# A change to a kernel

A Trainium2 kernel in raw Bass for eight cores. Each change is traced through the code before it is run; then its result is given, and at the end why.

## The inputs

From the reference program:

~~~python
kernel_name = 'mk_sandwich_d1_jaxref_2048_9138f5'
~~~

The reference program's inputs, by name, type and shape, before any split over the cores:

~~~text
L0_attn_hidden_states: float32 [4, 2048, 2048]
L0_attn_wq_a: float32 [2048, 64]
L0_attn_q_a_norm_w: float32 [64]
L0_attn_wq_b: float32 [64, 2048]
L0_attn_wkv_a: float32 [2048, 128]
L0_attn_kv_a_norm_w: float32 [64]
L0_attn_wkv_b: float32 [64, 2048]
L0_attn_wo: float32 [1024, 2048]
L0_ffn_W: float32 [2048, 2048]
L0_ffn_b: float32 [2048]
L0_ffn_lora_A: float32 [8, 16, 2048]
L0_ffn_lora_B: float32 [8, 2048, 16]
L0_ffn_gate_w: float32 [8, 2048]
L0_ffn_gate_b: float32 [8]
~~~

## The kernel

This version passes the check below. Parts that the changes do not touch are left out, as marked.

~~~python
import contextlib
import math
import numpy as np
import concourse.bass as bass
import concourse.mybir as mybir
from concourse.bass_utils import run_bass_kernel_spmd
F32 = mybir.dt.float32
BF16 = mybir.dt.bfloat16
AF = mybir.ActivationFunctionType
ALU = mybir.AluOpType
AX = mybir.AxisListType
D = 2048
SEQ = 2048
NB = 4
NH = 16
RT_F = 16
RT_O = 8
NQ = 1024
NE = 6
LAG = 3
NX = 5
SCALE = 128.0 ** -0.5
EPS_LN = 1e-5
EPS_RMS = 1e-6
GR = 4
NXT = 6
X_USES = []
for _rt in range(RT_F):
    if _rt >= GR and _rt % GR == 2:
        X_USES.append(("R", _rt // GR - 1))
    if _rt >= GR and _rt % GR == 3:
        X_USES += [("V", GR * (_rt // GR - 1) + i, half) for i in (0, 1) for half in (0, 1)]
    if _rt >= 2 * GR and _rt % GR == 0:
        X_USES += [("V", GR * (_rt // GR - 2) + i, half) for i in (2, 3) for half in (0, 1)]
X_USES += [("V", RT_F - 2 * GR + i, half) for i in (2, 3) for half in (0, 1)]
X_USES.append(("R", RT_F // GR - 1))
N_XA = len(X_USES)
X_USES += [("V", RT_F - GR + i, half) for i in range(GR) for half in (0, 1)]
X_AT = {use: k for k, use in enumerate(X_USES)}
def _yarn_cos_sin(seq_len=SEQ, dim=64):
    ROPE_BASE, FACTOR = 10000.0, 40.0
    BETA_FAST, BETA_SLOW = 32.0, 1.0
    ORIG_MAX, MSCALE = 4096, 0.707
    def mscale(scale, m=1.0):
        if scale <= 1:
            return 1.0
        return 0.1 * m * math.log(scale) + 1.0
    exponents = np.arange(0, dim, 2, dtype=np.float64) / dim
    freq_extra = 1.0 / ROPE_BASE ** exponents
    freq_inter = 1.0 / (FACTOR * ROPE_BASE ** exponents)
    def corr_dim(num_rot):
        return dim * math.log(ORIG_MAX / (num_rot * 2 * math.pi)) / (2 * math.log(ROPE_BASE))
# ... lines 53 to 67 left out
_PERM = np.arange(64).reshape(32, 2).T.reshape(64).copy()
_PERM_ROT = _PERM[(np.arange(64) + 32) % 64].copy()
class Ev:
    def __init__(self, st, nc, name):
        self.sem = st.enter_context(nc.semaphore(name))
        self.n = 0
    def after(self, inst):
        inst.then_inc(self.sem, 1)
        self.n += 1
        return self.n
class Stretch:
    def __init__(self, nc, at, end):
        self.nc, self.at, self.end = nc, at, end
    def take(self, name, shape, dt=BF16):
        size = int(np.prod(shape[1:])) * (4 if dt == F32 else 2)
        t = self.nc.alloc_sbuf_tensor_at(name, shape, dt, offset=self.at)
        self.at += -(-size // 32) * 32
        assert self.at <= self.end, (name, self.at, self.end)
        return t
SB_LO, SB_HI = 16512, 229344
def build_full():
    nc = bass.Bass("TRN2", target_bir_lowering=False)
    def din(name, shape):
        return nc.dram_tensor(name, shape, F32, kind="ExternalInput").ap()
# ... lines 92 to 108 left out
    out_d = nc.dram_tensor("out", [NQ, D], F32, kind="ExternalOutput").ap()
    with contextlib.ExitStack() as ST:
        E = ST.enter_context
        def sem(name):
            return E(nc.semaphore(name))
        always = Stretch(nc, SB_LO, SB_HI)
        ident_b = always.take("ident_b", [128, 128])
        ones_b = always.take("ones_b", [128, 128])
        ones_f = always.take("ones_f", [128, 1])
# ... lines 118 to 134 left out
        QX = [amem.take(f"QX{i}", [128, NQ]) for i in range(2)]
# ... lines 136 to 139 left out
        u_s = amem.take("u_s", [64, 512], F32)
        t_s = amem.take("t_s", [64, 512], F32)
        wmem = Stretch(nc, amem.at, SB_HI)
        d0 = wmem.at
        woL = [wmem.take(f"woL{p}", [128, NQ]) for p in range(8)]
        wo_b = wmem.take("wo_b", [128, 8 * D])
        Wt_sb = [wmem.take(f"Wt{t}", [128, D]) for t in range(RT_F)]
        agw_b = wmem.take("agw_b", [128, RT_F * 136])
        bcat_b = wmem.take("bcat_b", [128, D])
        one = Stretch(nc, d0, SB_HI)
        wkvbv_b = one.take("wkvbv_b", [64, NH * 64])
        sq = one.take("sq", [128, 512], F32)
        rs = one.take("rs", [128, 512], F32)
        blk_f = one.take("blk_f", [128, 128], F32)
        wqnt_b = one.take("wqnt_b", [64, NH * 64])
        wknt_b = one.take("wknt_b", [64, NH * 64])
        wqkva_b = one.take("wqkva_b", [128, RT_F * 256])
        st6 = [one.take(f"st6{i}", [128, 24], F32) for i in range(2)]
        mv = [one.take(f"mv{i}", [128, 2], F32) for i in range(2)]
        rstd = [one.take(f"rstd{i}", [128, 1], F32) for i in range(2)]
        xtmp = [one.take(f"xtmp{i}", [128, D], F32) for i in range(NXT)]
        lnb = [one.take(f"lnb{i}", [128, D]) for i in range(3)]
        slab = [one.take(f"slab{i}", [128, RT_F * 512]) for i in range(2)]
        two = Stretch(nc, a0, b0)
        xr = [two.take(f"xr{i}", [128, D], F32) for i in range(2)]
        three = Stretch(nc, b0, d0)
        xr += [three.take(f"xr{i}", [128, D], F32) for i in range(2, NX)]
        ln2b = [three.take(f"ln2b{i}", [128, D]) for i in range(2)]
        lnT2 = [three.take(f"lnT2_{i}", [128, D]) for i in range(2)]
        st6b = [three.take(f"st6b{i}", [128, 24], F32) for i in range(2)]
        st6c = [three.take(f"st6c{i}", [128, 24], F32) for i in range(2)]
        st6f = [three.take(f"st6f{i}", [128, 24], F32) for i in range(2)]
        mvb = [three.take(f"mvb{i}", [128, 2], F32) for i in range(2)]
        mvc = [three.take(f"mvc{i}", [128, 2], F32) for i in range(2)]
        mvf = [three.take(f"mvf{i}", [128, 2], F32) for i in range(2)]
        rstdb = [three.take(f"rstdb{i}", [128, 1], F32) for i in range(2)]
        rstdc = [three.take(f"rstdc{i}", [128, 1], F32) for i in range(2)]
        rstdf = [three.take(f"rstdf{i}", [128, 1], F32) for i in range(2)]
        nbw = three.take("nbw", [128, RT_O], F32)
        nbf = [three.take(f"nbf{i}", [128, 1], F32) for i in range(2)]
        nbo = [three.take(f"nbo{i}", [128, 1], F32) for i in range(2)]
# ... lines 181 to 192 left out
        psP = [PS1.enter_context(nc.psum_tensor(f"psP{i}", [128, 1024], F32)) for i in range(2)]
        psA = PS1.enter_context(nc.psum_tensor("psA", [128, 512], F32))
        psB = PS1.enter_context(nc.psum_tensor("psB", [128, 512], F32))
        psX = [PS1.enter_context(nc.psum_tensor(f"psX{i}", [128, 512], F32)) for i in range(2)]
        PS1.close()
        PS2 = contextlib.ExitStack()
        psS = [PS2.enter_context(nc.psum_tensor(f"psS{i}", [128, 1024], F32)) for i in range(2)]
        psO = [PS2.enter_context(nc.psum_tensor(f"psO{i}", [128, 512], F32)) for i in range(3)]
        psPr = PS2.enter_context(nc.psum_tensor("psPr", [128, 512], F32))
        PS2.close()
        psW = E(nc.psum_tensor("psW", [128, 2048], F32))
        psF = E(nc.psum_tensor("psF", [128, 2048], F32))
        d_small, d_rope, d_wq = sem("d_small"), sem("d_rope"), sem("d_wq")
        d_wqk, d_wkvbv, d_ident = sem("d_wqk"), sem("d_wkvbv"), sem("d_ident")
        d_rows, d_wqkva = sem("d_rows"), sem("d_wqkva")
        d_x = [sem(f"d_x{i}") for i in range(NXT)]
        d_wo, d_agw, d_bcat = sem("d_wo"), sem("d_agw"), sem("d_bcat")
        d_wt = [sem(f"d_wt{t}") for t in range(RT_F)]
        d_xr = [sem(f"d_xr{i}") for i in range(NX)]
        d_out = [sem(f"d_out{i}") for i in range(NX)]
        d_last = sem("d_last")
        p_eps, p_V1, p_blk = sem("p_eps"), sem("p_V1"), sem("p_blk")
        v_wq, v_stat, x_ln = sem("v_wq"), sem("v_stat"), sem("x_ln")
        a_lnrs, a_rstd, a_sq, a_lns, a_rs = sem("a_lnrs"), sem("a_rstd"), sem("a_sq"), sem("a_lns"), sem("a_rs")
        t_T, a_slab = sem("t_T"), sem("a_slab")
        t_PA, t_PB, t_X, x_X = sem("t_PA"), sem("t_PB"), sem("t_X"), sem("x_X")
        v_kp, v_ct, v_VL = sem("v_kp"), sem("v_ct"), sem("v_VL")
        p_row = sem("p_row")
        t_wqk, v_wqk, p_one, v_den = sem("t_wqk"), sem("v_wqk"), sem("p_one"), sem("v_den")
        v_den0 = sem("v_den0")
        t_S, t_O, t_Qa, t_Qb = sem("t_S"), sem("t_O"), sem("t_Qa"), sem("t_Qb")
        t_den, t_BC, a_exp = sem("t_den"), sem("t_BC"), sem("a_exp")
        v_qa, v_qx, v_oev, v_rec, v_wol = sem("v_qa"), sem("v_qx"), sem("v_oev"), sem("v_rec"), sem("v_wol")
        t_W, v_mvb, a_rb, v_x1 = sem("t_W"), sem("v_mvb"), sem("a_rb"), sem("v_x1")
        v_mvc, a_rc, v_ln2 = sem("v_mvc"), sem("a_rc"), sem("v_ln2")
        t_T2, a_T2, t_A, a_A = sem("t_T2"), sem("a_T2"), sem("t_A"), sem("a_A")
        v_e2, a_e2, v_xaw, t_XT, a_xaT = sem("v_e2"), sem("a_e2"), sem("v_xaw"), sem("t_XT"), sem("a_xaT")
        t_F, v_mvf, a_rf, v_nbo, v_y, a_out = sem("t_F"), sem("v_mvf"), sem("a_rf"), sem("v_nbo"), sem("v_y"), sem("a_out")
        vs = Ev(ST, nc, "v_self")
        as_ = Ev(ST, nc, "a_self")
        blk = E(nc.Block())
        @blk.sync
        def _sync(sp):
            for dst, src in ((qnw_b, qnw_d), (kvnw_b, kvnw_d), (gateb_b, gateb_d)):
                sp.dma_start(out=dst[:, :], in_=src[:, :]).then_inc(d_small, 16)
            for rt in range(RT_F):
                if rt >= NXT:
                    sp.wait_ge(x_ln, rt - NXT + 1)
                sp.dma_start(out=xtmp[rt % NXT][:, :],
                             in_=x_full[rt * 128:(rt + 1) * 128, :]).then_inc(d_x[rt % NXT], 16)
            sp.wait_ge(v_qx, 2 * NH)
            for q in range(NX):
                if q == 2:
                    sp.wait_ge(t_S, NH * RT_F)
                    sp.wait_ge(t_O, 2 * NH)
                sp.dma_start(out=xr[q][:, :],
                             in_=x_full[q * 128:(q + 1) * 128, :]).then_inc(d_xr[q], 16)
            for q in range(RT_O - 1):
                sp.wait_ge(a_out, q + 1)
                sp.dma_start(out=out_d[q * 128:(q + 1) * 128, :],
                             in_=xr[q % NX][:, :]).then_inc(d_out[q % NX], 16)
                if q + NX < RT_O:
                    sp.wait_ge(d_out[q % NX], 16 * (q // NX + 1))
                    sp.dma_start(out=xr[q % NX][:, :],
                                 in_=x_full[(q + NX) * 128:(q + NX + 1) * 128, :]).then_inc(d_xr[q % NX], 16)
            for c in range(4):
                sp.wait_ge(a_out, RT_O + c)
                sp.dma_start(out=out_d[(RT_O - 1) * 128:RT_O * 128, c * 512:(c + 1) * 512],
                             in_=xr[(RT_O - 1) % NX][:, c * 512:(c + 1) * 512]).then_inc(d_last, 16)
            for i in range(NX):
                sp.wait_ge(d_out[i], 16 * len(range(i, RT_O - 1, NX)))
            sp.wait_ge(d_last, 64)
        @blk.gpsimd
        def _pool(pl):
            pl.dma_start(out=ident_b[:, :], in_=ident_d[:, :]).then_inc(d_ident, 16)
            pl.dma_start(out=wqkva_b[:, :].rearrange("p (t c) -> p t c", c=256),
                         in_=wqkva_d.rearrange("(t p) c -> p t c", p=128)).then_inc(d_wqkva, 16)
# ... lines 270 to 290 left out
            pl.memset(wqbaug_b[0:64, NH * 192:], 0.0).then_inc(p_one, 1)
            pl.wait_ge(p_one, 4)
            for rt in range(RT_F):
                pl.memset(Vsb[rt][:, :].rearrange("p (h c) -> p h c", c=65)[:, :, 64:65],
                          1.0).then_inc(p_V1, 1)
            pl.memset(ones_b[:, :], 1.0).then_inc(p_row, 1)
            pl.memset(brow_b[:, :], 0.0).then_inc(p_row, 1)
            pl.wait_ge(p_row, 2)
            pl.dma_start(out=brow_b[0:1, :], in_=brow_d[:, :]).then_inc(d_rows, 16)
            pl.wait_ge(t_PB, RT_F // GR)
            pl.dma_start(out=wo_b[:, :].rearrange("p (t c) -> p t c", c=D),
                         in_=wo_d.rearrange("(t p) c -> p t c", p=128)).then_inc(d_wo, 16)
            for t in range(RT_F):
                pl.dma_start(out=Wt_sb[t][:, :],
                             in_=wt_d[t * 128:(t + 1) * 128, :]).then_inc(d_wt[t], 16)
            pl.dma_start(out=agw_b[:, :].rearrange("p (t c) -> p t c", c=136),
                         in_=agw_d.rearrange("(t p) c -> p t c", p=128)).then_inc(d_agw, 16)
            pl.dma_start(out=bcat_b[:, :], in_=bcat_d[:, :]).then_inc(d_bcat, 16)
        @blk.tensor
        def _tensor(te):
            def transposes(rt):
                te.wait_ge(x_ln, rt + 1)
                for half in range(2):
                    if rt >= 1:
                        te.wait_ge(a_slab, 2 * (rt - 1) + half + 1)
                    for t in range(8):
                        tt = half * 8 + t
                        mm = te.matmul(psP[half][:, t * 128:(t + 1) * 128],
                                       lnb[rt % 3][:, tt * 128:(tt + 1) * 128], ident_b[:, :],
                                       start=True, stop=True)
                    mm.then_inc(t_T, 1)
            def project(g):
                if g == 0:
                    te.wait_ge(d_wqkva, 16)
                te.wait_ge(a_slab, 2 * GR * (g + 1))
                if g >= 1:
                    te.wait_ge(a_sq, g)
                    te.wait_ge(v_ct, g)
                for ps, c, done in ((psA, 0, t_PA), (psB, 128, t_PB)):
                    for t in range(RT_F):
                        mm = te.matmul(ps[:, :], wqkva_b[:, t * 256 + c:t * 256 + c + 128],
                                       slab[g % 2][:, t * 512:(t + 1) * 512], start=(t == 0),
                                       stop=(t == RT_F - 1), skip_group_check=True)
                    mm.then_inc(done, 1)
            def wait_x(k):
                if 2 <= k < N_XA + 2:
                    te.wait_ge(x_X, k - 1)
                elif k >= N_XA + 2:
                    te.wait_ge(v_VL, k - 1 - N_XA)
            def squares(g):
                k = X_AT["R", g]
                if g == 0:
                    te.wait_ge(p_blk, 3)
                te.wait_ge(a_sq, g + 1)
                wait_x(k)
                te.matmul(psX[k % 2][:, :], blk_f[:, :], sq[:, :], start=True,
                          stop=True).then_inc(t_X, 1)
            def values(rt):
                if rt == 0:
                    te.wait_ge(d_wkvbv, 16)
                te.wait_ge(v_ct, rt // GR + 1)
                for half in range(2):
                    k = X_AT["V", rt, half]
                    wait_x(k)
                    te.matmul(psX[k % 2][:, :], cT[0:64, rt * 128:(rt + 1) * 128],
                              wkvbv_b[:, half * 512:(half + 1) * 512], start=True,
                              stop=True).then_inc(t_X, 1)
            def merge_qk():
                te.wait_ge(d_wqk, 32)
                for h in range(NH):
                    mm = te.matmul(psP[0][0:64, h * 64:(h + 1) * 64], wqnt_b[:, h * 64:(h + 1) * 64],
                                   wknt_b[:, h * 64:(h + 1) * 64], start=True, stop=True)
                mm.then_inc(t_wqk, 1)
            te.wait_ge(d_ident, 16)
            for rt in range(RT_F):
                transposes(rt)
                if rt >= 2 * GR and rt % GR == 0:
                    values(rt - 2 * GR + 2)
                    values(rt - 2 * GR + 3)
                if rt >= GR and rt % GR == 0:
                    project(rt // GR - 1)
                if rt >= GR and rt % GR == 2:
                    squares(rt // GR - 1)
                if rt >= GR and rt % GR == 3:
                    values(rt // GR * GR - GR)
                    values(rt // GR * GR - GR + 1)
            values(RT_F - GR - 2)
            values(RT_F - GR - 1)
            te.wait_ge(a_slab, 2 * RT_F)
            merge_qk()
            te.wait_ge(v_wq, 1)
            te.wait_ge(v_wqk, 1)
            te.wait_ge(p_one, 4)
            te.wait_ge(v_ct, RT_O // GR)
            for c in range(2):
                te.matmul(psP[c][:, 0:512], wqbaug_b[:, 0:128], rqT[:, c * 512:(c + 1) * 512],
                          start=True, stop=True).then_inc(t_Qa, 1)
                te.matmul(psP[c][:, 512:1024], wqbaug_b[:, 128:256], rqT[:, c * 512:(c + 1) * 512],
                          start=True, stop=True).then_inc(t_Qb, 1)
            project(RT_F // GR - 1)
            squares(RT_F // GR - 1)
            def query_a(h, c):
                mm = te.matmul(psPr[:, :], wqbaug_b[:, h * 192:h * 192 + 128],
                               rqT[:, c * 512:(c + 1) * 512], start=True, stop=True)
                if c == 1:
                    mm._wait_ge(v_qx, 2 * h + 1)
                elif h == 1:
                    mm._wait_ge(v_VL, 2 * GR)
                elif h >= 3:
                    mm._wait_ge(v_wol, 2 * (h - 2))
                elif h == 2:
                    mm._wait_ge(v_qx, 4)
                mm.then_inc(t_Qa, 1)
            def query_b(h, c):
                te.matmul(psPr[:, :], wqbaug_b[:, h * 192 + 128:h * 192 + 256],
                          rqT[:, c * 512:(c + 1) * 512], start=True,
                          stop=True).then_inc(t_Qb, 1)._wait_ge(v_qa, 2 * h + c + 1)
            def den_flip(h):
                te.wait_ge(v_den, 2 * h + 2)
                if h + 2 < NH:
                    te.wait_ge(v_qx, 2 * (h + 2) + 2)
                else:
                    te.wait_ge(v_wol, 2 * h)
                for c in range(8):
                    mm = te.matmul(psPr[:, c:c + 1], den_b[:, c * 128:(c + 1) * 128],
                                   ones_f[:, 0:1], start=True, stop=True)
                mm.then_inc(t_den, 1)
            def rec_spread(h, half):
                if half == 0:
                    te.wait_ge(v_rec, h + 1)
                else:
                    te.wait_ge(v_wol, 2 * h + 1)
                for c in range(4):
                    mm = te.matmul(psPr[:, c * 128:(c + 1) * 128],
                                   bass.AP(recT_b, 4 * half + c, [[8, 128], [0, 128]]),
                                   ident_b[:, :], start=True, stop=True)
                mm.then_inc(t_BC, 1)
            def scores(g):
                h, kt = divmod(g, RT_F)
                if kt == 0:
                    te.wait_ge(v_qx, 2 * h + 2)
                for c in range(2):
                    mm = te.matmul(psS[g % 2][:, c * 512:(c + 1) * 512],
                                   cT[:, kt * 128:(kt + 1) * 128],
                                   QX[h % 2][:, c * 512:(c + 1) * 512], start=True, stop=True)
                    if c == 0 and g >= 2:
                        mm._wait_ge(a_exp, g - 1)
                mm.then_inc(t_S, 1)
            def attend(g):
                h, kt = divmod(g, RT_F)
                for c in range(2):
                    i = 2 * h + c
                    mm = te.matmul(psO[i % 3][0:65, :], Vsb[kt][:, h * 65:(h + 1) * 65],
                                   eS[g % NE][:, c * 512:(c + 1) * 512], start=(kt == 0),
                                   stop=(kt == RT_F - 1), skip_group_check=True)
                    if kt == 0 and i >= 3:
                        mm._wait_ge(v_oev, i - 2)
                    if kt == RT_F - 1:
                        mm.then_inc(t_O, 1)
# ... lines 450 to 454 left out
            for g in range(NH * RT_F):
                h, kt = divmod(g, RT_F)
                scores(g)
                if g >= LAG:
                    attend(g - LAG)
                if h == 0 and kt in (0, 2, 3, 5):
                    values(RT_F - GR + (0, 2, 3, 5).index(kt))
                if h == 0 and kt == 11:
                    te.wait_ge(v_VL, 2 * GR)
                if h + 1 < NH:
# ... lines 465 to 482 left out
            def project_part(q, ps, c, pairs):
                for p in pairs:
                    mm = te.matmul(ps[:, c * 512:(c + 1) * 512], woL[p][:, q * 128:(q + 1) * 128],
                                   wo_b[:, p * D + c * 512:p * D + (c + 1) * 512],
                                   start=(p == 0), stop=(p == 7), skip_group_check=True)
                return mm
            def project_out(q, ps):
                for c in range(4):
                    project_part(q, ps, c, range(8)).then_inc(t_W, 1)
            def flip2(q):
                te.wait_ge(v_ln2, q + 1)
                te.wait_ge(v_x1, q + 1)
                for bi in range(4):
                    for t in range(4):
                        tt = bi * 4 + t
                        mm = te.matmul(psW[:, tt * 128:(tt + 1) * 128],
                                       ln2b[q % 2][:, tt * 128:(tt + 1) * 128], ident_b[:, :],
                                       start=True, stop=True)
                    mm.then_inc(t_T2, 1)
            def gate(q):
                for t in range(RT_F):
                    if t % 4 == 0:
                        te.wait_ge(a_T2, 4 * q + t // 4 + 1)
                    mm = te.matmul(psW[:, 0:136], lnT2[q % 2][:, t * 128:(t + 1) * 128],
                                   agw_b[:, t * 136:(t + 1) * 136], start=(t == 0),
                                   stop=(t == RT_F - 1), skip_group_check=True)
                mm.then_inc(t_A, 1)
            def feed(q, c):
                for t in range(RT_F):
                    if q == 0 and c == 0:
                        te.wait_ge(d_wt[t], 16)
                    te.matmul(psF[:, c * 512:(c + 1) * 512], lnT2[q % 2][:, t * 128:(t + 1) * 128],
                              Wt_sb[t][:, c * 512:(c + 1) * 512], start=(t == 0), stop=False,
                              skip_group_check=True)
            def flip_xa(q):
                te.wait_ge(v_xaw, q + 1)
                te.matmul(psF[:, 1536:1664], xaw[q % 2][:, :], ident_b[:, :], start=True,
                          stop=True).then_inc(t_XT, 1)
            def feed_end(q, c):
                te.matmul(psF[:, c * 512:(c + 1) * 512], xaT[q % 2][:, :],
                          bcat_b[:, c * 512:(c + 1) * 512], start=False, stop=False,
                          skip_group_check=True)
                te.matmul(psF[:, c * 512:(c + 1) * 512], ones_b[:, :],
                          brow_b[:, c * 512:(c + 1) * 512], start=False, stop=True,
                          skip_group_check=True).then_inc(t_F, 1)
            te.wait_ge(d_wo, 16)
            te.wait_ge(v_wol, 2 * (NH - 2))
# ... lines 530 to 559 left out
                    flip2(q + 1)
                feed(q, 3)
                feed_end(q, 3)
                if q + 1 < RT_O:
                    gate(q + 1)
                if q + 2 < RT_O:
                    te.wait_ge(a_A, q + 2)
                    project_out(q + 2, psW)
        @blk.scalar
        def _scalar(ac):
            def inv_std(rt):
                i2 = rt % 2
                ac.wait_ge(v_stat, rt + 1)
                if rt >= 2:
                    ac.wait_ge(x_ln, rt - 1)
                ac.activation(rstd[i2][:, :], mv[i2][:, 1:2], AF.Ln,
                              bias=eps_b[:, 0:1]).then_inc(a_lnrs, 1)
                ac.wait_ge(a_lnrs, rt + 1)
                ac.activation(rstd[i2][:, :], rstd[i2][:, :], AF.Exp,
                              scale=-0.5).then_inc(a_rstd, 1)
            def slab_out(rt):
                for half in range(2):
                    ac.wait_ge(t_T, 2 * rt + half + 1)
                    if rt >= 2 * GR and half == 0:
                        ac.wait_ge(t_PB, rt // GR - 1)
                    ac.activation(
                        slab[rt // GR % 2][:, :].rearrange("p (t r) -> p t r", r=512)[
                            :, half * 8:(half + 1) * 8, rt % GR * 128:(rt % GR + 1) * 128],
                        psP[half][:, :].rearrange("p (t r) -> p t r", r=128),
                        AF.Identity).then_inc(a_slab, 1)
            def square(g):
                own = g < RT_O // GR
                ac.wait_ge(t_PA, g + 1)
                if g >= 1:
                    ac.wait_ge(t_X, X_AT["R", g - 1] + 1)
                mm = ac.activation(sq[0:64, :], psA[0:64, :], AF.Square)
                if own:
                    ac.wait_ge(t_PB, g + 1)
                    mm = ac.activation(sq[64:128, :], psB[0:64, :], AF.Square)
                mm.then_inc(a_sq, 1)
            def inv_rms(g):
                k = X_AT["R", g]
                n = 128 if g < RT_O // GR else 64
                ac.wait_ge(t_X, k + 1)
                if g >= 1:
                    ac.wait_ge(v_ct, g)
                ac.activation(rs[0:n, :], psX[k % 2][0:n, :], AF.Ln, scale=1.0 / 64.0,
                              bias=eps_r[0:n, 0:1]).then_inc(x_X, 1)
                ac.wait_ge(x_X, k + 1)
                ac.activation(rs[0:n, :], rs[0:n, :], AF.Exp, scale=-0.5).then_inc(a_rs, 1)
            def values_out(rt):
                for half in range(2):
                    k = X_AT["V", rt, half]
                    ac.wait_ge(t_X, k + 1)
                    ac.activation(
                        Vsb[rt][:, half * 520:(half + 1) * 520].rearrange("p (h c) -> p h c", c=65)[:, :, 0:64],
                        psX[k % 2][:, :].rearrange("p (h c) -> p h c", c=64),
                        AF.Identity).then_inc(x_X, 1)
            ac.wait_ge(p_eps, 2)
            inv_std(0)
            for rt in range(RT_F):
                if rt + 1 < RT_F:
                    inv_std(rt + 1)
                if rt >= GR and rt % GR == 1:
                    square(rt // GR - 1)
                slab_out(rt)
                if rt >= 2 * GR and rt % GR == 0:
                    values_out(rt - 2 * GR + 2)
                    values_out(rt - 2 * GR + 3)
                if rt >= GR and rt % GR == 2:
                    inv_rms(rt // GR - 1)
                if rt >= GR and rt % GR == 3:
                    values_out(rt // GR * GR - GR)
                    values_out(rt // GR * GR - GR + 1)
            values_out(RT_F - GR - 2)
            values_out(RT_F - GR - 1)
            square(RT_F // GR - 1)
            inv_rms(RT_F // GR - 1)
            for g in range(NH * RT_F):
                ac.activation(eS[g % NE][:, :], psS[g % 2][:, :], AF.Exp,
                              scale=SCALE).then_inc(a_exp, 1)._wait_ge(t_S, g + 1)
            def rsd(dst, mvt):
                n = as_.after(ac.activation(dst[:, :], mvt[:, 1:2], AF.Ln, bias=eps_b[:, 0:1]))
                ac.wait_ge(as_.sem, n)
                return ac.activation(dst[:, :], dst[:, :], AF.Exp, scale=-0.5)
            def rs_wo(q):
                ac.wait_ge(v_mvb, q + 1)
                rsd(rstdb[q % 2], mvb[q % 2]).then_inc(a_rb, 1)
            def rs_ln2(q):
                ac.wait_ge(v_mvc, q + 1)
                rsd(rstdc[q % 2], mvc[q % 2]).then_inc(a_rc, 1)
            def rs_ff(q):
                ac.wait_ge(v_mvf, q + 1)
                rsd(rstdf[q % 2], mvf[q % 2]).then_inc(a_rf, 1)
            def flip2_out(q):
                if q >= 2:
                    ac.wait_ge(t_F, 4 * (q - 1))
                for bi in range(4):
                    ac.wait_ge(t_T2, 4 * q + bi + 1)
                    ac.activation(lnT2[q % 2][:, bi * 512:(bi + 1) * 512],
                                  psW[:, bi * 512:(bi + 1) * 512], AF.Identity).then_inc(a_T2, 1)
            def gate_out(q):
                ac.wait_ge(t_A, q + 1)
                if q >= 2:
                    ac.wait_ge(v_xaw, q - 1)
                ac.activation(a_sb[q % 2][:, :], psW[:, 0:136], AF.Identity).then_inc(a_A, 1)
            def gate_exp(q):
                ac.wait_ge(v_e2, q + 1)
                ac.activation(e2s[:, :], e2s[:, :], AF.Exp).then_inc(a_e2, 1)
            def xa_out(q):
                ac.wait_ge(t_XT, q + 1)
                if q >= 2:
                    ac.wait_ge(t_F, 4 * (q - 1))
                ac.activation(xaT[q % 2][:, :], psF[:, 1536:1664], AF.Identity).then_inc(a_xaT, 1)
            def shift_out(q):
                ac.wait_ge(v_nbo, q + 1)
                for c in range(4 if q == RT_O - 1 else 1):
                    cols = slice(c * 512, (c + 1) * 512) if q == RT_O - 1 else slice(0, D)
                    ac.wait_ge(v_y, q + 1 + c)
                    ac.activation(xr[q % NX][:, cols], xr[q % NX][:, cols], AF.Identity,
                                  bias=nbo[q % 2][:, 0:1]).then_inc(a_out, 1)
            rs_wo(0)
            rs_ln2(0)
# ... lines 683 to 696 left out
                    rs_wo(q + 2)
                if q + 1 < RT_O:
                    xa_out(q + 1)
                if q + 2 < RT_O:
                    rs_ln2(q + 2)
                    flip2_out(q + 2)
                    gate_out(q + 2)
        @blk.vector
        def _vector(ve):
            def ln_stats(rt):
                i2 = rt % 2
                ve.wait_ge(d_x[rt % NXT], 16 * (rt // NXT + 1))
                for i in range(4):
                    n = vs.after(ve.bn_stats(st6[i2][:, i * 6:(i + 1) * 6],
                                             xtmp[rt % NXT][:, i * 512:(i + 1) * 512]))
                ve.wait_ge(vs.sem, n)
                if rt >= 2:
                    ve.wait_ge(a_lnrs, rt - 1)
                    ve.wait_ge(x_ln, rt - 1)
                ve.bn_aggr(mv[i2][:, :], st6[i2][:, :]).then_inc(v_stat, 1)
            def norm(rt):
                i2 = rt % 2
                ve.wait_ge(a_rstd, rt + 1)
                if rt >= 3:
                    ve.wait_ge(t_T, 2 * (rt - 2))
                ve.tensor_scalar(lnb[rt % 3][:, :], xtmp[rt % NXT][:, :], mv[i2][:, 0:1],
                                 rstd[i2][:, 0:1], ALU.subtract, op1=ALU.mult).then_inc(x_ln, 1)
            def rope_keys(g):
                cols = slice(g * 512, (g + 1) * 512)
                if g == 0:
                    ve.wait_ge(d_rope, 32)
                ve.wait_ge(t_PB, g + 1)
                if g >= 1:
                    ve.wait_ge(v_kp, g)
                ve.tensor_tensor(u_s[:, :], psA[64:128, :], cosk_b[:, cols], ALU.mult)
                n = vs.after(ve.tensor_tensor(t_s[:, :], psB[64:128, :], sink_b[:, cols], ALU.mult))
                ve.wait_ge(vs.sem, n)
                ve.tensor_tensor(cT[64:128, cols], u_s[:, :], t_s[:, :], ALU.add).then_inc(v_kp, 1)
            def latents(g):
                cols = slice(g * 512, (g + 1) * 512)
                if g == 0:
                    ve.wait_ge(d_small, 48)
                ve.wait_ge(a_rs, g + 1)
                if g < RT_O // GR:
                    ve.tensor_tensor(rqT[0:64, cols], psB[0:64, :], rs[64:128, :], ALU.mult)
                ve.scalar_tensor_tensor(cT[0:64, cols], psA[0:64, :], kvnw_b[:, 0:1], rs[0:64, :],
                                        ALU.mult, ALU.mult).then_inc(v_ct, 1)
            wq3 = wqbaug_b[0:64, 0:NH * 192].rearrange("p (h c) -> p h c", c=192)
            ln_stats(0)
            for rt in range(RT_F):
                if rt + 1 < RT_F:
                    ln_stats(rt + 1)
                if rt >= GR and rt % GR == 3:
                    latents(rt // GR - 1)
                norm(rt)
                if rt >= GR and rt % GR == 1:
                    rope_keys(rt // GR - 1)
                if rt == GR:
                    ve.wait_ge(d_wq, 16)
                    ve.wait_ge(d_small, 48)
                    ve.tensor_scalar(wq3[:, :, 64:192], wq3[:, :, 64:192], qnw_b[:, 0:1], None,
                                     ALU.mult).then_inc(v_wq, 1)
            ve.memset(den_b[:, :], 0.0).then_inc(v_den0, 1)
            ve.wait_ge(t_wqk, 1)
            ve.tensor_scalar(wq3[:, :, 0:64], psP[0][0:64, :].rearrange("p (h c) -> p h c", c=64),
                             qnw_b[:, 0:1], None, ALU.mult).then_inc(v_wqk, 1)
            def query_a(h, c):
                cols = slice(c * 512, (c + 1) * 512)
                ve.wait_ge(t_Qa, 2 * h + c + 1)
                if h >= 2 and c == 0:
                    ve.wait_ge(t_S, (h - 1) * RT_F)
                ve.tensor_copy(QX[h % 2][0:64, cols], psPr[0:64, :])
                ve.tensor_tensor(u_s[:, :], psPr[64:128, :], cosk_b[:, cols],
                                 ALU.mult).then_inc(v_qa, 1)
            def query_b(h, c):
                cols = slice(c * 512, (c + 1) * 512)
                ve.wait_ge(t_Qb, 2 * h + c + 1)
                n = vs.after(ve.tensor_tensor(t_s[:, :], psPr[0:64, :], sink_b[:, cols], ALU.mult))
                ve.wait_ge(vs.sem, n)
                ve.tensor_tensor(QX[h % 2][64:128, cols], u_s[:, :], t_s[:, :],
                                 ALU.add).then_inc(v_qx, 1)
            def heads_evict(h, c):
                i = 2 * h + c
                ve.wait_ge(t_O, i + 1)
                if h >= 1:
                    ve.wait_ge(v_wol, 2 * (h - 1) + c + 1)
                ve.tensor_copy(O_s[:, c * 512:(c + 1) * 512],
                               psO[i % 3][0:65, :]).then_inc(v_oev, 1)
            def den_split(h, c):
                cols = slice(c * 512, (c + 1) * 512)
                ve.wait_ge(v_oev, 2 * h + c + 1)
                if h >= 1:
                    ve.wait_ge(t_den, h)
                n = vs.after(ve.tensor_copy(den_b[0:1, cols], O_s[64:65, cols]))
                ve.wait_ge(vs.sem, n)
                ve.tensor_tensor(den_b[32:33, cols], O_s[64:65, cols], den_b[0:1, cols],
                                 ALU.subtract).then_inc(v_den, 1)
            def inverse(h):
                ve.wait_ge(t_den, h + 1)
                with nc.allow_low_precision(reason="1/denom stored bf16 for the broadcast matmul"):
                    ve.reciprocal(recT_b[:, :], psPr[:, 0:8]).then_inc(v_rec, 1)
            def heads_out(h, c):
                p, ph = h // 2, h % 2
                cols = slice(c * 512, (c + 1) * 512)
                ve.wait_ge(v_oev, 2 * h + 2)
                ve.wait_ge(t_BC, 2 * h + c + 1)
                ve.tensor_tensor(woL[p][ph * 64:(ph + 1) * 64, cols], O_s[0:64, cols],
                                 psPr[0:64, :], ALU.mult).then_inc(v_wol, 1)
            ve.wait_ge(v_kp, RT_F // GR - 1)
            for c in range(2):
                cols = slice(c * 512, (c + 1) * 512)
                ve.wait_ge(t_Qb, c + 1)
                ve.tensor_copy(QX[0][0:64, cols], psP[c][0:64, 0:512])
                ve.tensor_tensor(u_s[:, :], psP[c][64:128, 0:512], cosk_b[:, cols],
                                 ALU.mult).then_inc(v_qa, 1)
                n = vs.after(ve.tensor_tensor(t_s[:, :], psP[c][0:64, 512:1024], sink_b[:, cols],
                                              ALU.mult))
                ve.wait_ge(vs.sem, n)
                ve.tensor_tensor(QX[0][64:128, cols], u_s[:, :], t_s[:, :],
# ... lines 816 to 820 left out
            for rt in range(RT_F - GR, RT_F):
                for half in range(2):
                    k = X_AT["V", rt, half]
                    ve.wait_ge(t_X, k + 1)
                    ve.tensor_copy(
                        Vsb[rt][:, half * 520:(half + 1) * 520].rearrange("p (h c) -> p h c", c=65)[:, :, 0:64],
                        psX[k % 2][:, :].rearrange("p (h c) -> p h c", c=64)).then_inc(v_VL, 1)
            ve.wait_ge(v_den0, 1)
# ... lines 829 to 851 left out
            def wo_stats(q, ps, c):
                ve.wait_ge(t_W, 4 * q + c + 1)
                return vs.after(ve.bn_stats(st6b[q % 2][:, c * 6:(c + 1) * 6],
                                            ps[:, c * 512:(c + 1) * 512]))
            def wo_mean(q, n):
                ve.wait_ge(vs.sem, n)
                ve.bn_aggr(mvb[q % 2][:, :], st6b[q % 2][:, :]).then_inc(v_mvb, 1)
            def wo_add(q, ps):
# ... lines 860 to 862 left out
                ve.scalar_tensor_tensor(xq[:, :], ps[:, :], rstdb[q % 2][:, 0:1], xq[:, :],
                                        ALU.mult, ALU.add).then_inc(v_x1, 1)
                ve.wait_ge(v_x1, q + 1)
                for c in range(4):
# ... lines 867 to 870 left out
                ve.scalar_tensor_tensor(nbw[:, q:q + 1], mvb[q % 2][:, 0:1], -1.0,
                                        rstdb[q % 2][:, :], ALU.mult, ALU.mult)
            def ln2(q):
                ve.wait_ge(a_rc, q + 1)
                if q >= 2:
                    ve.wait_ge(t_T2, 4 * (q - 1))
                ve.tensor_scalar(ln2b[q % 2][:, :], xr[q % NX][:, :], mvc[q % 2][:, 0:1],
                                 rstdc[q % 2][:, 0:1], ALU.subtract, op1=ALU.mult).then_inc(v_ln2, 1)
            def gate_a(q):
                ve.wait_ge(a_A, q + 1)
                n = vs.after(ve.tensor_tensor(lg[:, :], a_sb[q % 2][:, 128:136], gateb_b[:, :],
                                              ALU.add))
                ve.wait_ge(vs.sem, n)
                n = vs.after(ve.max(m8[:, :], lg[:, :]))
                ve.wait_ge(vs.sem, n)
                ve.tensor_tensor(e2s[:, :], m8[:, 1:2], m8[:, 0:1], ALU.subtract).then_inc(v_e2, 1)
            def gate_b(q):
                ve.wait_ge(a_e2, q + 1)
# ... lines 889 to 891 left out
                ve.wait_ge(vs.sem, n)
                n = vs.after(ve.tensor_tensor(g2[:, :], e2s[:, :], g1[:, :], ALU.mult))
                ve.wait_ge(vs.sem, n)
                n = vs.after(ve.tensor_tensor(gd[:, :], g1[:, :], g2[:, :], ALU.subtract))
                ve.wait_ge(vs.sem, n)
                ve.tensor_scalar(w8a[:, :], lg[:, :], m8[:, 0:1], gd[:, 0:1], ALU.is_ge, op1=ALU.mult)
                n = vs.after(ve.tensor_scalar(w8[:, :], lg[:, :], m8[:, 1:2], g2[:, 0:1], ALU.is_ge,
                                              op1=ALU.mult))
                ve.wait_ge(vs.sem, n)
                n = vs.after(ve.tensor_tensor(w8[:, :], w8[:, :], w8a[:, :], ALU.add))
# ... lines 902 to 904 left out
                ve.tensor_tensor(xaw[q % 2][:, :].rearrange("p (a b) -> p a b", a=8),
                                 a_sb[q % 2][:, 0:128].rearrange("p (a b) -> p a b", a=8),
                                 bass.AP(w8, 0, [[8, 128], [1, 8], [0, 16]]),
                                 ALU.mult).then_inc(v_xaw, 1)
            def ff_stats(q, c):
                ve.wait_ge(t_F, 4 * q + c + 1)
                return vs.after(ve.bn_stats(st6f[q % 2][:, c * 6:(c + 1) * 6],
                                            psF[:, c * 512:(c + 1) * 512]))
            def ff_mean(q, n):
                ve.wait_ge(vs.sem, n)
                ve.bn_aggr(mvf[q % 2][:, :], st6f[q % 2][:, :]).then_inc(v_mvf, 1)
            def ff_add(q):
# ... lines 917 to 920 left out
                n = vs.after(ve.scalar_tensor_tensor(nbf[q % 2][:, :], mvf[q % 2][:, 0:1], -1.0,
                                                     rstdf[q % 2][:, :], ALU.mult, ALU.mult))
                for c in range(4 if q == RT_O - 1 else 1):
                    cols = slice(c * 512, (c + 1) * 512) if q == RT_O - 1 else slice(0, D)
                    ve.scalar_tensor_tensor(xq[:, cols], psF[:, cols], rstdf[q % 2][:, 0:1],
                                            xq[:, cols], ALU.mult, ALU.add).then_inc(v_y, 1)
                    if c == 0:
                        ve.wait_ge(vs.sem, n)
# ... lines 929 to 960 left out
def make_in_maps(ins):
# ... lines 962 to 969 left out
    W = np.asarray(ins["L0_ffn_W"], dtype=np.float32)
# ... lines 971 to 1003 left out
    for c in range(8):
        b, half = c // 2, c % 2
        order = np.arange(SEQ) if half == 0 else np.r_[NQ:SEQ, 0:NQ]
        m = dict(shared)
        m["x_full"] = np.ascontiguousarray(hs[b][order])
# ... lines 1009 to 1012 left out
def kernel(**ins):
    in_maps = make_in_maps(ins)
    nc = build_full()
    res = run_bass_kernel_spmd(nc, in_maps, core_ids=list(range(8)))
    out = np.empty((NB, SEQ, D), np.float32)
    for c in range(8):
        b, half = c // 2, c % 2
        out[b, half * NQ:(half + 1) * NQ, :] = np.asarray(res.results[c]["out"])
    return out
~~~

## The check

Each version is built for the chip and then run in the instruction-level simulator with its race detector on. The run must end, and the outputs must be finite and agree with the reference within bounds. A version can fail by a data race, a semaphore race, a deadlock, NaN or inf, wrong values, a read of memory that it has not written, or a refusal by the build. The simulator fills memory that was never written with NaN and refuses most reads of bytes that still belong to an earlier tile. The race detector takes semaphore waits and drains, with what follows from them, as order. Queue order serves between TensorE's matmuls and transposes, except in the row-tile case below; on another engine it does not order a compute instruction's write after an earlier compute instruction's read, whatever the distance. It also counts as data races, when nothing orders them, two engines on one PSUM bank and 32-partition quadrant, reads included; two matmuls from different row tiles of one tiling mode into one bank and quadrant; and two Pool instructions in which different Q7 cores both read or both write the same 16 partitions, the cores being counted from each operand's start partition. A wait on an engine's compute instruction covers its earlier compute instructions. Most reads of SBUF or PSUM bytes last written under another tensor's name are refused, padding included.

## Change 1, to the kernel above

~~~diff
--- before.py
+++ after.py
@@ -157,6 +157,7 @@
         st6 = [one.take(f"st6{i}", [128, 24], F32) for i in range(2)]
         mv = [one.take(f"mv{i}", [128, 2], F32) for i in range(2)]
         rstd = [one.take(f"rstd{i}", [128, 1], F32) for i in range(2)]
+        nbias = [one.take(f"nbias{i}", [128, 1], F32) for i in range(2)]
         xtmp = [one.take(f"xtmp{i}", [128, D], F32) for i in range(NXT)]
         lnb = [one.take(f"lnb{i}", [128, D]) for i in range(3)]
         slab = [one.take(f"slab{i}", [128, RT_F * 512]) for i in range(2)]
@@ -214,7 +215,8 @@
         p_eps, p_V1, p_blk = sem("p_eps"), sem("p_V1"), sem("p_blk")
         v_wq, v_stat, x_ln = sem("v_wq"), sem("v_stat"), sem("x_ln")
         a_lnrs, a_rstd, a_sq, a_lns, a_rs = sem("a_lnrs"), sem("a_rstd"), sem("a_sq"), sem("a_lns"), sem("a_rs")
-        t_T, a_slab = sem("t_T"), sem("a_slab")
+        d_T = [sem(f"d_T{i}") for i in range(3)]
+        v_nb = sem("v_nb")
         t_PA, t_PB, t_X, x_X = sem("t_PA"), sem("t_PB"), sem("t_X"), sem("x_X")
         v_kp, v_ct, v_VL = sem("v_kp"), sem("v_ct"), sem("v_VL")
         p_row = sem("p_row")
@@ -235,11 +237,21 @@
         def _sync(sp):
             for dst, src in ((qnw_b, qnw_d), (kvnw_b, kvnw_d), (gateb_b, gateb_d)):
                 sp.dma_start(out=dst[:, :], in_=src[:, :]).then_inc(d_small, 16)
-            for rt in range(RT_F):
-                if rt >= NXT:
-                    sp.wait_ge(x_ln, rt - NXT + 1)
+            def load(rt):
                 sp.dma_start(out=xtmp[rt % NXT][:, :],
                              in_=x_full[rt * 128:(rt + 1) * 128, :]).then_inc(d_x[rt % NXT], 16)
+            for rt in range(NXT):
+                load(rt)
+            for rt in range(RT_F):
+                sp.wait_ge(x_ln, rt + 1)
+                if rt >= 2 * GR:
+                    sp.wait_ge(t_PB, rt // GR - 1)
+                sp.dma_start_transpose(
+                    out=slab[rt // GR % 2][:, :].rearrange("p (t r) -> p t r", r=512)[
+                        :, :, rt % GR * 128:(rt % GR + 1) * 128],
+                    in_=lnb[rt % 3][:, :]).then_inc(d_T[rt % 3], 16)
+                if rt + NXT < RT_F:
+                    load(rt + NXT)
             sp.wait_ge(v_qx, 2 * NH)
             for q in range(NX):
                 if q == 2:
@@ -308,21 +320,11 @@
             pl.dma_start(out=bcat_b[:, :], in_=bcat_d[:, :]).then_inc(d_bcat, 16)
         @blk.tensor
         def _tensor(te):
-            def transposes(rt):
-                te.wait_ge(x_ln, rt + 1)
-                for half in range(2):
-                    if rt >= 1:
-                        te.wait_ge(a_slab, 2 * (rt - 1) + half + 1)
-                    for t in range(8):
-                        tt = half * 8 + t
-                        mm = te.matmul(psP[half][:, t * 128:(t + 1) * 128],
-                                       lnb[rt % 3][:, tt * 128:(tt + 1) * 128], ident_b[:, :],
-                                       start=True, stop=True)
-                    mm.then_inc(t_T, 1)
             def project(g):
                 if g == 0:
                     te.wait_ge(d_wqkva, 16)
-                te.wait_ge(a_slab, 2 * GR * (g + 1))
+                for rt in range(GR * g, GR * (g + 1)):
+                    te.wait_ge(d_T[rt % 3], 16 * (rt // 3 + 1))
                 if g >= 1:
                     te.wait_ge(a_sq, g)
                     te.wait_ge(v_ct, g)
@@ -363,7 +365,6 @@
                 mm.then_inc(t_wqk, 1)
             te.wait_ge(d_ident, 16)
             for rt in range(RT_F):
-                transposes(rt)
                 if rt >= 2 * GR and rt % GR == 0:
                     values(rt - 2 * GR + 2)
                     values(rt - 2 * GR + 3)
@@ -376,7 +377,6 @@
                     values(rt // GR * GR - GR + 1)
             values(RT_F - GR - 2)
             values(RT_F - GR - 1)
-            te.wait_ge(a_slab, 2 * RT_F)
             merge_qk()
             te.wait_ge(v_wq, 1)
             te.wait_ge(v_wqk, 1)
@@ -577,16 +577,13 @@
                 ac.wait_ge(a_lnrs, rt + 1)
                 ac.activation(rstd[i2][:, :], rstd[i2][:, :], AF.Exp,
                               scale=-0.5).then_inc(a_rstd, 1)
-            def slab_out(rt):
-                for half in range(2):
-                    ac.wait_ge(t_T, 2 * rt + half + 1)
-                    if rt >= 2 * GR and half == 0:
-                        ac.wait_ge(t_PB, rt // GR - 1)
-                    ac.activation(
-                        slab[rt // GR % 2][:, :].rearrange("p (t r) -> p t r", r=512)[
-                            :, half * 8:(half + 1) * 8, rt % GR * 128:(rt % GR + 1) * 128],
-                        psP[half][:, :].rearrange("p (t r) -> p t r", r=128),
-                        AF.Identity).then_inc(a_slab, 1)
+            def norm(rt):
+                i2 = rt % 2
+                ac.wait_ge(v_nb, rt + 1)
+                if rt >= 3:
+                    ac.wait_ge(d_T[rt % 3], 16 * (rt // 3))
+                ac.activation(lnb[rt % 3][:, :], xtmp[rt % NXT][:, :], AF.Identity,
+                              bias=nbias[i2][:, 0:1], scale=rstd[i2][:, 0:1]).then_inc(x_ln, 1)
             def square(g):
                 own = g < RT_O // GR
                 ac.wait_ge(t_PA, g + 1)
@@ -620,9 +617,9 @@
             for rt in range(RT_F):
                 if rt + 1 < RT_F:
                     inv_std(rt + 1)
+                norm(rt)
                 if rt >= GR and rt % GR == 1:
                     square(rt // GR - 1)
-                slab_out(rt)
                 if rt >= 2 * GR and rt % GR == 0:
                     values_out(rt - 2 * GR + 2)
                     values_out(rt - 2 * GR + 3)
@@ -714,13 +711,13 @@
                     ve.wait_ge(a_lnrs, rt - 1)
                     ve.wait_ge(x_ln, rt - 1)
                 ve.bn_aggr(mv[i2][:, :], st6[i2][:, :]).then_inc(v_stat, 1)
-            def norm(rt):
+            def norm_bias(rt):
                 i2 = rt % 2
                 ve.wait_ge(a_rstd, rt + 1)
-                if rt >= 3:
-                    ve.wait_ge(t_T, 2 * (rt - 2))
-                ve.tensor_scalar(lnb[rt % 3][:, :], xtmp[rt % NXT][:, :], mv[i2][:, 0:1],
-                                 rstd[i2][:, 0:1], ALU.subtract, op1=ALU.mult).then_inc(x_ln, 1)
+                if rt >= 2:
+                    ve.wait_ge(x_ln, rt - 1)
+                ve.scalar_tensor_tensor(nbias[i2][:, :], mv[i2][:, 0:1], -1.0, rstd[i2][:, :],
+                                        ALU.mult, ALU.mult).then_inc(v_nb, 1)
             def rope_keys(g):
                 cols = slice(g * 512, (g + 1) * 512)
                 if g == 0:
@@ -746,9 +743,9 @@
             for rt in range(RT_F):
                 if rt + 1 < RT_F:
                     ln_stats(rt + 1)
+                norm_bias(rt)
                 if rt >= GR and rt % GR == 3:
                     latents(rt // GR - 1)
-                norm(rt)
                 if rt >= GR and rt % GR == 1:
                     rope_keys(rt // GR - 1)
                 if rt == GR:
~~~

### Trace

1. The hunks, in order.
 - `nbias`: two [128,1] F32 tiles in `one`, after `rstd`; later `one` tiles move by 64 bytes.
 - Semaphores: `t_T` and `a_slab` go; `d_T[0..2]` and `v_nb` come.
 - `_sync`: six loads up front, then per rt a wait on `x_ln`, a transpose DMA `lnb`→`slab`, and load rt+6.
 - `_tensor`: `transposes` goes; `project` waits on `d_T`; the `a_slab` wait before `merge_qk` goes.
 - `_scalar`: `slab_out` goes; `norm` on ACT writes `lnb` and increments `x_ln`; it runs before `square`.
 - `_vector`: `norm` becomes `norm_bias`, writing `nbias`, placed before `latents`.

2. Space. `one` holds 18944 bytes up to `wqkva_b`, then 192+64+64+64 for the small tiles, 49152 for `xtmp`, 12288 for `lnb` and 32768 for `slab`: 113536. `wmem`, from the same d0, takes 16384+32768+65536+4352+4096 = 123136. The older stretch stays the larger, so the growth fits.

3. Is the transpose legal? The source is `lnb[rt % 3]`, [128,2048] BF16; the destination view is [128,16,128] with steps 512 and 1. The Trainium skill's DMA page asks for a 2-byte dtype, an SBUF destination, a partition count in multiples of 16, 32-byte alignment and an HWDGE issuer. `take` rounds to 32, the column offset is rt%4 × 256 bytes, and SP issues. Partitions stay in dim 0. The 3-D form should give out[p,t,r] = in[r,128t+p], which is the removed matmul layout `psP[half][:, t*128...]` copied to `(p t r)`. The builder's handling of that 3-D view is not printed; the layout itself agrees. That page also warns that two transposing streams corrupt each other; every printed transpose is on SP, one stream.

4. Values of `norm`. ACT computes Identity(rstd·x + nbias) with nbias = −mean·rstd, equal to the old (x−mean)·rstd up to rounding. `scale` and `bias` are [128,1] operands, which ACTIVATE takes. `scalar_tensor_tensor` has fp32 [128,1] operands in SBUF, all starting at partition 0.

5. Who writes before `norm(rt)` reads? It waits `v_nb >= rt+1`. DVE raised that after `a_rstd >= rt+1`, hence after Exp wrote `rstd`; DVE had also passed `d_x` in `ln_stats(rt)`, so `xtmp` is loaded. ACT's read of its own `rstd` result is therefore ordered through DVE and not by queue alone. `mv`, read by `norm_bias`, was written by `bn_aggr`; `a_rstd` follows `v_stat`, so that read is ordered as well.

6. Writes after reads on the two-slot tiles, rt=2 and rt=9.
 - `nbias[0]` at rt=2: `x_ln >= 1`, so `norm(0)` has read it. At rt=9, `x_ln >= 8` covers `norm(7)`.
 - `rstd[0]` at rt=2: `inv_std` waits `x_ln >= 1`; `norm(0)` had waited `v_nb >= 1`, so DVE's read is covered too.
 - `mv[0]` at rt=2: `a_lnrs >= 1` covers the Ln read and `x_ln >= 1` covers `norm_bias(0)` through `v_nb`.
 - `st6[0]` at rt=2: does only DVE queue order protect it? `norm_bias(0)` comes earlier on DVE and waits `a_rstd >= 1`, which follows `v_stat` 1, so `bn_aggr(0)` is complete.

7. `xtmp` reload. `load(6)` follows `sp.wait_ge(x_ln, 1)`. `norm(0)` is ACT's reader; DVE's `bn_stats` readers precede `v_nb`. At rt=9 `load(15)` follows `x_ln >= 10`, covering both readers of tile 9.

8. `lnb` reuse. `norm(3)` waits `d_T[0] >= 16`, the completion of transpose 0. `norm(15)` waits `d_T[0] >= 80`: transposes 0, 3, 6, 9, 12. Could two transposes in flight share a semaphore and meet a wait early? Transpose 3 is issued after `x_ln >= 4`, and `norm(3)` required transpose 0 at its full count. One DMA per semaphore is in flight, so each multiple of 16 has one meaning.

9. `slab`. `project(0)` waits `d_T[0]` 16, `d_T[1]` 16, `d_T[2]` 16, `d_T[0]` 32: tiles 0 to 3. `project(3)` waits for 12 (`d_T[0]` 80), 13 (`d_T[1]` 80), 14 (`d_T[2]` 80), 15 (`d_T[0]` 96). Sixteen blocks times four column groups fill all 8192 columns. Overwriting: transpose 8 waits `t_PB >= 1` and transpose 12 waits `t_PB >= 2`; `t_PB` comes after the B matmuls, with the A ones earlier on TensorE. Tiles 8 to 11 use slab 0 and 12 to 15 slab 1, matching those groups. Neighbouring transposes write disjoint column ranges.

10. Removed waits. `merge_qk` now makes the first writes to `psP[0]`; the removed readers of `psP` were in `slab_out`. The later query writes wait `v_wqk`, and `scores` reuses those banks after `v_qx >= 2`. Pool's overlay of `xtmp`, `lnb` and `slab` waits `t_PB >= 4`: `project(3)` passed `d_T` for 12 to 15, those transposes followed `x_ln`, and earlier tiles precede on that chain. `nbias` reads precede `x_ln` and are covered. `values`, `squares` and the query products keep their own `v_ct`, `a_sq`, `v_wq` and `p_one` waits. Whether an unprinted line still names `t_T` or `a_slab` cannot be seen.

11. Can the loops lock? Start: DVE does stats 0 and 1, ACT does `inv_std(0)`, DVE's `norm_bias(0)` follows, then ACT `inv_std(1)`, `norm(0)`. DVE's stats for tile 1 need no `x_ln`. At iteration 5, `rope_keys(0)` and `square(0)` want `project(0)`, which needs transposes 0 to 3. At iteration 7, `norm_bias(7)` wants `a_rstd` 8, done by ACT in iteration 6; `latents(0)` wants `a_rs` 1, also from iteration 6; then `values(0)` and `values_out(0)` follow. At rt=8 SP stops for `t_PB` 1, given long before; at rt=12 for `t_PB` 2, from `project(1)`, needing tiles 4 to 7, `a_sq` 1 and `v_ct` 1. `project(2)` needs tiles 8 to 11 and `v_ct` 2, from `latents(1)` at iteration 11, fed by `inv_rms(1)` at iteration 10. `norm(15)` needs transpose 12, free after `t_PB` 2. No wait points forward around a cycle.

12. PSUM `psA`/`psB` sharing is unchanged: `rope_keys(g)` still precedes `latents(g)` on DVE, and `project(g+1)` waits `a_sq` and `v_ct`. Putting `norm_bias` before `latents` touches no PSUM.

13. Weighing: no fault found. The riskiest new access is the SP transpose from `lnb` into `slab`; reuse of `lnb` is closed by `ac.wait_ge(d_T[rt % 3], 16 * (rt // 3))`, and of `slab` by `sp.wait_ge(t_PB, rt // GR - 1)`. The remaining doubt is the builder's treatment of the 3-D transposed destination. The forecast is a pass.

Verdict before the run: it passes the check (chance of passing: 80 in 100).

### Result

The version passed the check. It also gave the right result on a Trainium2 chip.

## Why change 1 passed

A near version failed with a semaphore race:

~~~text
SemaphoreRace: Activation (I-3265) waits for semaphore $155 d_T >= 16, which can be met by SP (I-198) (incremented it to 16) and also by SP (I-201) (incremented it to 32): on hardware the wait may pass after either.
~~~

From that version to this one:

~~~diff
--- before.py
+++ after.py
@@ -216,5 +216,5 @@
         v_wq, v_stat, x_ln = sem("v_wq"), sem("v_stat"), sem("x_ln")
         a_lnrs, a_rstd, a_sq, a_lns, a_rs = sem("a_lnrs"), sem("a_rstd"), sem("a_sq"), sem("a_lns"), sem("a_rs")
-        d_T = sem("d_T")
+        d_T = [sem(f"d_T{i}") for i in range(3)]
         v_nb = sem("v_nb")
         t_PA, t_PB, t_X, x_X = sem("t_PA"), sem("t_PB"), sem("t_X"), sem("x_X")
@@ -250,5 +250,5 @@
                     out=slab[rt // GR % 2][:, :].rearrange("p (t r) -> p t r", r=512)[
                         :, :, rt % GR * 128:(rt % GR + 1) * 128],
-                    in_=lnb[rt % 3][:, :]).then_inc(d_T, 16)
+                    in_=lnb[rt % 3][:, :]).then_inc(d_T[rt % 3], 16)
                 if rt + NXT < RT_F:
                     load(rt + NXT)
@@ -324,5 +324,6 @@
                 if g == 0:
                     te.wait_ge(d_wqkva, 16)
-                te.wait_ge(d_T, 16 * GR * (g + 1))
+                for rt in range(GR * g, GR * (g + 1)):
+                    te.wait_ge(d_T[rt % 3], 16 * (rt // 3 + 1))
                 if g >= 1:
                     te.wait_ge(a_sq, g)
@@ -581,5 +582,5 @@
                 ac.wait_ge(v_nb, rt + 1)
                 if rt >= 3:
-                    ac.wait_ge(d_T, 16 * (rt - 2))
+                    ac.wait_ge(d_T[rt % 3], 16 * (rt // 3))
                 ac.activation(lnb[rt % 3][:, :], xtmp[rt % NXT][:, :], AF.Identity,
                               bias=nbias[i2][:, 0:1], scale=rstd[i2][:, 0:1]).then_inc(x_ln, 1)
@@ -614,9 +615,8 @@
             ac.wait_ge(p_eps, 2)
             inv_std(0)
-            norm(0)
             for rt in range(RT_F):
                 if rt + 1 < RT_F:
                     inv_std(rt + 1)
-                    norm(rt + 1)
+                norm(rt)
                 if rt >= GR and rt % GR == 1:
                     square(rt // GR - 1)
@@ -744,7 +744,7 @@
                 if rt + 1 < RT_F:
                     ln_stats(rt + 1)
+                norm_bias(rt)
                 if rt >= GR and rt % GR == 3:
                     latents(rt // GR - 1)
-                norm_bias(rt)
                 if rt >= GR and rt % GR == 1:
                     rope_keys(rt // GR - 1)
~~~

The place where it could most easily break is the completion count of the transpose DMAs that SP issues while earlier ones may still be in flight. A wait on a DMA count has one meaning only if no other unordered DMA can supply the same increments. The message applies that rule, and the DMA page agrees: two DMAs in flight on one semaphore can fill each other's counts, hence one semaphore per in-flight slot.

Here `d_T[rt % 3]` keeps it. Transposes rt and rt+3 share a semaphore, and `ac.wait_ge(d_T[rt % 3], 16 * (rt // 3))` stands inside `norm`, before the activation that writes tile rt. SP issues transpose 3 only after `x_ln >= 4`, so transpose 0 has its full 16 by then.

The near version had one `d_T`. Its `ac.wait_ge(d_T, 16 * (rt - 2))` asks for 16 at rt=3, while transposes 0 and 1 can both be in flight. The message says so: `d_T >= 16` can be met by SP (I-198) or SP (I-201), which raise the count to 16 and 32 and so are transposes 0 and 1. If 1 counts first, `norm(3)` may overwrite `lnb[0]` while transpose 0 still reads it. The moved `norm` and `norm_bias` calls do not bear on that message.

The trace in hindsight. The forecast was right. Step 8 decided it: it asked whether two transposes in flight could meet one wait, and closed that with the wait before `norm(3)`. Step 9's counts recount correctly: tiles 12 to 15 need 80, 80, 80 and 96.

Step 2's sums recount correctly too: `st6` takes 2×96 = 192, while `mv`, `rstd` and `nbias` take 64 each, and the tiles up to `wqkva_b` take 2048+2048+2048+512+2048+2048+8192 = 18944. The total 113536 stands, below 123136. 

Steps 3 and 13 left open the builder's 3-D transposed destination; the pass and the chip result settle it. Step 10's doubt about unprinted uses of `t_T` and `a_slab` is settled too.

To carry over. When a change hands buffer reuse to DMA completions, check for each wait that no other unordered DMA can supply the increments it counts; with rotating buffers, one semaphore per buffer does this if the buffer's next use waits for the full count.
